# A change to a kernel

A Trainium2 kernel in raw Bass for eight cores. Each change is traced through the code before it is run; then its result is given, and at the end why.

## The inputs

From the reference program:

~~~python
kernel_name = 'mk_recurrent_d1_jaxref_1024_638c44'
def setup_inputs(seed: int = 0):
    np.random.seed(seed)
    _w = jnp.asarray
    def _L0_attn_setup():
        import jax, jax.numpy as jnp
        import numpy as np
        D_MODEL = 1024
        N_HEADS = 16
        def get_freqs(seq, n_dim):
            inv = 1.0 / 10000.0 ** (jnp.arange(0, n_dim, 2, dtype=jnp.float32) / n_dim)
            pos = jnp.arange(seq, dtype=jnp.float32)
            return pos[:, None] * inv[None, :]
        def rope(x, freq):
            xf = x.astype(jnp.float32)
            x1 = xf[..., 0::2]
            x2 = xf[..., 1::2]
            cos = jnp.cos(freq)[None, :, None, :]
            sin = jnp.sin(freq)[None, :, None, :]
            r1 = x1 * cos - x2 * sin
            r2 = x1 * sin + x2 * cos
            out = jnp.stack([r1, r2], axis=-1).reshape(x.shape)
            return out.astype(x.dtype)
        key = jax.random.key(seed)
        k1, k2, k3, k4, k5 = jax.random.split(key, 5)
        batch, seq = (2, 2048)
        x = jax.random.normal(k1, (batch, seq, D_MODEL), dtype=jnp.float16)
        scale = jnp.float16(0.02)
        qw = jax.random.normal(k2, (D_MODEL, D_MODEL), dtype=jnp.float16) * scale
        kw = jax.random.normal(k3, (D_MODEL, D_MODEL), dtype=jnp.float16) * scale
        vw = jax.random.normal(k4, (D_MODEL, D_MODEL), dtype=jnp.float16) * scale
        ow = jax.random.normal(k5, (D_MODEL, D_MODEL), dtype=jnp.float16) * scale
        return {'x': x, 'qw': qw, 'kw': kw, 'vw': vw, 'ow': ow}
    _L0_attn_in = _L0_attn_setup()
    def _L0_ffn_setup():
        import jax, jax.numpy as jnp
        import numpy as np
        K = 2
        key = jax.random.key(seed)
        k1, k2, k3, k4 = jax.random.split(key, 4)
        B, S, D, E, O = (4, 2048, 1024, 8, 1024)
        x = jax.random.normal(k1, (B, S, D), dtype=jnp.float32)
        Wg = jax.random.normal(k2, (E, D), dtype=jnp.float32) * 0.02
        We = jax.random.normal(k3, (E, O, D), dtype=jnp.float32) * (1.0 / np.sqrt(D))
        be = jax.random.normal(k4, (E, O), dtype=jnp.float32) * 0.01
        return {'x': x, 'Wg': Wg, 'We': We, 'be': be}
    _L0_ffn_in = _L0_ffn_setup()
    _d = {
        "L0_attn_x": _L0_attn_in["x"],
        "L0_attn_qw": _L0_attn_in["qw"],
        "L0_attn_kw": _L0_attn_in["kw"],
        "L0_attn_vw": _L0_attn_in["vw"],
        "L0_attn_ow": _L0_attn_in["ow"],
        "L0_ffn_Wg": _L0_ffn_in["Wg"],
        "L0_ffn_We": _L0_ffn_in["We"],
        "L0_ffn_be": _L0_ffn_in["be"],
    }
    _x0 = _d["L0_attn_x"]
    _d["L0_attn_x"] = jax.random.normal(jax.random.fold_in(jax.random.key(seed), 1), (16, 2048, 1024), dtype=_x0.dtype)
    del _x0
    return _d
~~~

## The kernel

This version passes the check below. Parts that the changes do not touch are left out, as marked.

~~~python
import contextlib
import numpy as np
import concourse.bass as bass
import concourse.mybir as mybir
from concourse.bass_utils import run_bass_kernel_spmd
F32 = mybir.dt.float32
F16 = mybir.dt.float16
I32 = mybir.dt.int32
ALU = mybir.AluOpType
AF = mybir.ActivationFunctionType
AX = mybir.AxisListType
NCORE = 8
D = 1024
S = 2048
NSEQ = 2
T = NSEQ * S
NT = T // 128
NTS = S // 128
NH = 16
HD = 64
NCH = 8
NE = 8
NQG = 4
NG = T // 512
NSLOT = T * 2 // 128 + NE - 1
NROW = NSLOT * 128
EPS16 = float(np.float16(1e-5))
NHP = NH // 2
VP = 192
XG = 4
NGRP = (NSLOT + XG - 1) // XG
SC = 1.0 / 32.0
# ... lines 33 to 63 stand in the diff
for _lo in (0, 4):
    QK += [(g, pr) for g in range(GA, NG) for pr in range(_lo, _lo + 4)]
USE = [8 * i for i in range(GA)] + [8 * GA + 4 * i for i in range(6)]
# ... lines 67 to 71 left out
def _turn(slot, pos, t, gated=True):
    TURNS.setdefault((slot, pos), []).append((t, gated))
    if gated:
# ... lines 75 to 102 left out
for _i, _g in enumerate((1,) + STAT_ORDER):
    for _t in range(4 * _g, 4 * _g + 4):
        RC[_t] = 5 + _i
TURN_SEQ = [(t, True) for t in range(4)]
# ... lines 107 to 114 left out
GATE_SEQ = [t for g in GATE_ORDER for t in range(4 * g, 4 * g + 4)]
# ... lines 116 to 131 left out
N = len(STEPS)
NI = N // 2
# ... lines 134 to 136 left out
def make_plan():
# ... lines 138 to 144 left out
    def qk_atoms(gps):
        return [("qk", (gp, ab, c)) for gp in gps for ab in range(2)
                for c in range(NCH)]
    for i, g in enumerate(range(GA, NG)):
        front += v_atoms(g)
        front += qk_atoms(range(8 * GA + 4 * i, 8 * GA + 4 * i + 4))
    front += qk_atoms(range(8 * GA + 12, 64))
    front.append(("fdone", 0))
# ... lines 153 to 171 stand in the diff
        lastu[4 * (hu // NHP) + qg] = u
    def load(n):
        w = 512 - first_col(STEPS[n][3], STEPS[n][4])
# ... lines 175 to 178 left out
    for i in range(NI):
# ... lines 180 to 182 left out
        act.append(a0 + a1 + (1.7 if tail else 0.0))
        pe.append(p0 + p1)
    quota = [0.0] * NI
    def spread(lo_i, hi_i, n):
        lo, hi = 0.0, 20.0
        for _ in range(60):
            lam = (lo + hi) / 2
            got = sum(max(0.0, (lam * act[i] - pe[i]) / 0.216)
                      for i in range(lo_i, hi_i))
            lo, hi = (lam, hi) if got < n else (lo, lam)
        for i in range(lo_i, hi_i):
# ... lines 194 to 200 stand in the diff
    g_last = False
    credit = 0.0
    seen = set()
    a_next = 0
# ... lines 205 to 211 stand in the diff
    gated = []
    zs_at = {}
# ... lines 214 to 238 stand in the diff
        plan.append((kind, j))
        if kind in ("half0", "begin"):
# ... lines 241 to 271 stand in the diff
    def act_ops(i, most):
        done = 0
        for x in list(gated):
            k, stage, at = x
            if stage == 3:
                if at < i:
                    plan.append(("zs", k))
                    zs_at[k] = i
                    gated.remove(x)
                    try_gather(i)
            elif at < i or stage > 0:
# ... lines 283 to 289 stand in the diff
        if due_x is not None:
            plan.append(("tailx", due_x))
            due_x = None
        act_ops(i, 4 if len(gated) > 3 else 2)
        if i < NI:
            credit += quota[i]
        while credit >= 1.0 and (units or open_) and i < NI:
# ... lines 297 to 327 left out
    try_aload(NI)
    k = NI + 1
    while units or open_:
# ... lines 331 to 334 left out
            try_aload(k)
            continue
        put(k, open_.pop(0))
# ... lines 338 to 349 stand in the diff
for _kind, _j in PLAN:
    _u = unit_of(_kind, _j)
    if _u is not None and _u not in UID:
# ... lines 353 to 360 stand in the diff
        MOE_N[_j[:2]] = len(MOE_N)
def bank(*u):
    return UID[u] % 2, UID[u] // 2
def build_nc():
    nc = bass.Bass("TRN2", target_bir_lowering=False)
    x_h = nc.dram_tensor("x_c", [T, D], F16, kind="ExternalInput").ap()
    qw_h = nc.dram_tensor("qw", [D, D], F16, kind="ExternalInput").ap()
    kw_h = nc.dram_tensor("kw", [D, D], F16, kind="ExternalInput").ap()
    vw_h = nc.dram_tensor("vw", [D, D], F16, kind="ExternalInput").ap()
    ow_h = nc.dram_tensor("ow", [D, D], F16, kind="ExternalInput").ap()
    wg_h = nc.dram_tensor("wg", [NE, D], F32, kind="ExternalInput").ap()
# ... lines 372 to 380 left out
    out_h = nc.dram_tensor("out_c", [T, D], F32, kind="ExternalOutput").ap()
    we16 = nc.dram_tensor("we16", [16, 128, NE * 512], F16,
                          kind="Internal").ap()
    q_sp = nc.dram_tensor("q_sp", [NSEQ, 4, 2, 128, S], F16,
                          kind="Internal").ap()
    k_sp = nc.dram_tensor("k_sp", [NSEQ, 4, 2, 128, S], F16,
                          kind="Internal").ap()
    v_sp = nc.dram_tensor("v_sp", [NSEQ, NHP, 128, NTS, VP], F16,
                          kind="Internal").ap()
# ... lines 390 to 396 stand in the diff
            nc.sbuf_tensor(name, shape, dt))[:]
        AR = sbt("AR", [128, 102400], F16)
        ar0 = nc.sbuf_base - 204800
        def c16(off, cols):
            return AR[:, off // 2:off // 2 + cols]
        def c32(off, cols):
            return AR[:, off // 2:off // 2 + 2 * cols].bitcast(F32)
# ... lines 404 to 431 left out
        kT = [c16(65536, 2048), c16(79872, 2048)]
        qT = [c16(69632, 2048), c16(83968, 2048)]
        vS = [c16(73728, NTS * VP), c16(88064, NTS * VP)]
        expb = [c16(94208 + 2048 * i, 1024) for i in range(4)]
        att = [c16(102400 + 1024 * i, 512) for i in range(2)]
        wmTs = c16(104448, 256)
        at2 = [c32(196608 + 2048 * i, 512) for i in range(2)]
        lnb = c32(200704, 512)
        rb = c32(202752, 512)
        xsT = [c16(188416, 4096), c16(180224, 4096)]
# ... lines 442 to 460 stand in the diff
        cap = sbt("cap", [128, 128], F16)
        wgT = sbt("wgT", [128, NCH * 24], F16)
# ... lines 463 to 470 stand in the diff
        r8 = [sbt("r8_%d" % i, [128, 8], F32) for i in range(8)]
        rts = sbt("rts", [1, NSLOT + 1], F32)
        warm = sbt("warm", [128, 4], F32)
        bst = sbt("bst", [128, 48], F32)
        mv = sbt("mv", [128, 2 * NT], F32)
        mvh = sbt("mvh", [128, 2 * NT], F16)
        mneg = sbt("mneg", [128, NT], F32)
        s16 = sbt("s16", [128, NT], F16)
        r16 = sbt("r16", [128, NT], F16)
        rcp = sbt("rcp", [128, NT], F32)
# ... lines 481 to 489 left out
        w132 = sbt("w132", [128, NT], F32)
        w232 = sbt("w232", [128, NT], F32)
# ... lines 492 to 494 left out
        PC6 = ctx.enter_context(nc.psum_tensor("PC6", [128, 512], F32))[:]
        PC7 = ctx.enter_context(nc.psum_tensor("PC7", [128, 512], F32))[:]
        PCs = [PC6, PC7]
        t6 = PC6.bitcast(F16)
        t7 = PC7.bitcast(F16)
        one = lambda n: ctx.enter_context(nc.semaphore(n))
        ring = lambda n, k: [one("%s%d" % (n, i)) for i in range(k)]
# ... lines 502 to 506 left out
        s_zer, s_one, s_cap, s_von = (one("s_zer"), one("s_one"),
                                      one("s_cap"), one("s_von"))
        s_wgs, s_wgp, s_wgt = one("s_wgs"), one("s_wgp"), one("s_wgt")
        s_bn, s_xc, s_rc, s_xn = (one("s_bn"), one("s_xc"), one("s_rc"),
                                  one("s_xn"))
        s_s16, s_sqr = one("s_s16"), one("s_sqr")
        s_tp, s_tev = one("s_tp"), one("s_tev")
        s_gate, s_gev, s_v, s_vev = (one("s_gate"), one("s_gev"),
                                     one("s_v"), one("s_vev"))
        s_qk, s_rope, s_add = one("s_qk"), one("s_rope"), one("s_add")
        s_rv, s_msk, s_cnt, s_route = (one("s_rv"), one("s_msk"),
# ... lines 518 to 530 stand in the diff
                                          one("s_pve"))
        s_ln, s_rb, s_att = one("s_ln"), one("s_rb"), one("s_att")
        s_cmb, s_sig, s_zs, s_ot = (one("s_cmb"), ring("s_sig", 3),
                                    one("s_zs"), one("s_ot"))
        s_mm, s_ev = ring("s_mm", 2), ring("s_ev", 2)
        d3 = lambda a: a.rearrange("q (t e) -> q t e", e=8)
        bc = lambda a: a.unsqueeze(2).broadcast_to([128, NT, 8])
        pair = lambda a, lo, hi: a.rearrange("q (hh c) -> q hh c",
                                             hh=2)[:, :, lo:hi]
        rows = lambda t: slice(t * 128, (t + 1) * 128)
# ... lines 541 to 553 left out
            b = 2 if g == 6 else (0 if g == 7 else g % 2)
            return xnT[b][:, c * 512:(c + 1) * 512]
        def ev(e, *u):
# ... lines 557 to 565 stand in the diff
            for t in range(1, 4):
                e.dma_start(xtile(t), x_h[rows(t), :]).then_inc(sx0[t], 16)
# ... lines 568 to 605 left out
            for kind, j in PLAN:
# ... lines 607 to 623 left out
                elif kind == "wm" and j[0] == 1:
                    for hf in range(2):
# ... lines 626 to 630 left out
                        ).then_inc(swm, 16)
# ... lines 632 to 650 left out
                elif kind == "moe" and j[2] == NCH - 1:
                    t, half = j[0], j[1]
                    n = MOE_N[(t, half)]
                    if t % XG == XG - 1 or t == NSLOT - 1:
                        x = half * NGRP + t // XG + 2
                        b, k = bank("moe", t, half)
                        e.wait_ge(s_mm[b], k + 1)
# ... lines 658 to 664 stand in the diff
                        e.dma_start(wcol[x][:, :], we16[x, :, :]
                                    ).then_inc(swe, 16)
# ... lines 667 to 696 stand in the diff
        def load_x(e, g):
            e.dma_start(
                xn[:, 4 * g * D:4 * (g + 1) * D].rearrange(
# ... lines 700 to 740 left out
        def load_xs(e, x):
            g = x % NGRP
            n = min(XG * 128, NROW - g * XG * 128)
# ... lines 744 to 747 left out
        def load_a(e, a):
            b, gi = a % 2, A_GROUP[a]
            s, tg = gi // 4, gi % 4
            last = max(u for u, un in enumerate(UNITS)
                       if un[1] // NHP == s and un[2] == tg)
# ... lines 753 to 761 stand in the diff
                        ).then_inc(saT[b], 16)
        def gpsimd_prog(e):
# ... lines 764 to 766 left out
            e.dma_start(be16s[0:8, :], be_h[:, :]).then_inc(sbe, 16)
# ... lines 768 to 785 left out
            bound = e.to_reg(NROW - 1)
            e.wait_ge(s_pos, 1)
            e.wait_ge(szf, 16)
            for t in range(NT):
                for pi in (pos1i, pos2i):
                    e.indirect_dma_start(
# ... lines 792 to 795 left out
                        bounds_check=bound, oob_is_err=False
                    ).then_inc(ssc[t // 4], 16)
            e.wait_ge(s_zix, 1)
            for x in range(NE):
                e.indirect_dma_start(
# ... lines 801 to 804 left out
                    bounds_check=bound, oob_is_err=False
# ... lines 806 to 818 left out
            ev(e, "tr", 31, 0)
            cast_in(4)
            ev(e, "v", 31, 0)
            ev(e, "v", 31, 1)
# ... lines 823 to 826 left out
            ev(e, "qk", 51, 0)
            ev(e, "qk", 51, 1)
# ... lines 829 to 842 stand in the diff
                    ev(e, "moe", NSLOT - 1, 1)
                    for i in range(4):
                        e.wait_ge(sys_[i], 16 * len(range(i, 2 * NSLOT, 4)))
# ... lines 846 to 874 stand in the diff
        def vector_prog(e):
            e.memset(ones16[:, :], 1.0).then_inc(s_one)
# ... lines 877 to 885 left out
            def centre(lo, hi):
# ... lines 887 to 896 left out
                e.tensor_scalar(s16[:, lo:hi], mk[:, 1, :], EPS16, None,
                                op0=ALU.add).then_inc(s_s16)
                e.wait_ge(s_bn, nb[0])
                for t in range(lo, hi):
                    e.tensor_scalar(xtile(t), xtile(t), mneg[:, t:t + 1],
                                    None, op0=ALU.add).then_inc(s_xc)
# ... lines 903 to 914 left out
            def gate_sum(q):
                g = GATE_ORDER[q]
                e.wait_ge(s_gate, 4 * (q + 1))
                e.tensor_reduce(
# ... lines 919 to 921 left out
                    axis=AX.X, op=ALU.add).then_inc(s_gev)
            def turned_by(gp, ab, PG):
                src = PG.unsqueeze(1).broadcast_to([128, 2, 512])
# ... lines 925 to 941 left out
            def rope(gp):
                PG = PA if gp % 2 == 0 else PB
# ... lines 944 to 957 left out
            e.tensor_copy(wgs[0:8, 0:D], wgf[0:8, :]).then_inc(s_wgs)
# ... lines 959 to 962 left out
            e.tensor_copy(wgs[0:8, D:2 * D], wgr[0:8, :]).then_inc(s_wgs)
# ... lines 964 to 975 left out
            def done(ins):
# ... lines 977 to 980 left out
            def top(lg, oh, vmax, sel):
# ... lines 982 to 1008 left out
            def place():
# ... lines 1010 to 1039 left out
                for oh, pi, pf in ((oh1, pos1i, w1t), (oh2, pos2i, w2t)):
# ... lines 1041 to 1048 left out
                    else:
                        e.tensor_copy(pi[:, :], pf[:, :]).then_inc(s_pos)
# ... lines 1051 to 1072 left out
                done(e.tensor_reduce(
                    rts[0:1, 0:NSLOT],
                    rte[0:1, :].rearrange("q (i e) -> q i e", e=8),
                    axis=AX.X, op=ALU.add))
                e.wait_ge(s_rv, nv[0])
                done(e.tensor_scalar(rts[0:1, 0:NSLOT], rts[0:1, 0:NSLOT],
                                     float(NE - 1), 512.0, op0=ALU.min,
                                     op1=ALU.mult))
                e.wait_ge(s_rv, nv[0])
# ... lines 1082 to 1091 stand in the diff
                                ).then_inc(s_w)
                e.wait_ge(s_w, 1)
                e.reciprocal(w1t[:, :], dent[:, :]).then_inc(s_w)
# ... lines 1095 to 1099 left out
                e.tensor_copy(w132[:, :], w116[:, :]).then_inc(s_w)
                e.wait_ge(s_w, 6)
                e.tensor_copy(w232[:, :], w216[:, :]).then_inc(s_w)
                e.tensor_tensor(d3(wm32[:, :]), d3(oh1), bc(w132[:, :]),
                                op=ALU.mult).then_inc(s_w)
                e.wait_ge(s_w, 8)
                e.tensor_tensor(d3(l2a[:, :]), d3(oh2), bc(w232[:, :]),
                                op=ALU.mult).then_inc(s_w)
# ... lines 1108 to 1129 left out
            e.tensor_scalar(cap[:, :], tri[:, :], 65504.0, None,
                            op0=ALU.mult).then_inc(s_cap)
# ... lines 1132 to 1134 left out
            for kind, j in PLAN:
                if kind == "tr":
# ... lines 1137 to 1139 left out
                    e.tensor_copy(xnT_of(t), (t6, t7)[b].rearrange(
                        "p (c n) -> p c n", c=NCH)).then_inc(s_ev[b])
                elif kind == "v" and j[2] == NCH - 1:
# ... lines 1143 to 1150 left out
                    ).then_inc(s_ev[b])
                elif kind == "qk" and j[2] == NCH - 1:
# ... lines 1153 to 1157 left out
                    turned_by(gp, ab, PCs[b]).then_inc(s_ev[b])
# ... lines 1159 to 1162 left out
                elif kind == "wm":
# ... lines 1164 to 1166 left out
                    e.tensor_copy(wmTs[:, 128 * hf:128 * hf + 128],
                                  (t6, t7)[b][:, 0:128]).then_inc(s_ev[b])
# ... lines 1169 to 1192 left out
                elif kind == "moe" and j[2] == NCH - 1:
                    t, half = j[0], j[1]
                    b, k = bank("moe", t, half)
# ... lines 1196 to 1198 left out
                    if n >= 4:
                        e.wait_ge(sys_[n % 4], 16 * (n // 4))
                    e.wait_ge(s_mm[b], k + 1)
# ... lines 1202 to 1248 stand in the diff
                                  for t in range(4 * g, 4 * g + 4)])}
            def root(lo, hi):
                e.wait_ge(s_s16, RC[lo])
# ... lines 1252 to 1259 left out
            def turned():
                t, gated = TURN_SEQ[ti[0]]
                ti[0] += 1
                e.wait_ge(s_tp, ti[0])
                src = t6.rearrange("p (c n) -> p c n", c=NCH)
                if t < 16 or not gated:
                    e.copy(xnT_of(t), src).then_inc(s_tev)
# ... lines 1267 to 1269 left out
            def v_out(i):
                g, tt, half = i // 8, (i // 2) % 4, i % 2
# ... lines 1272 to 1320 left out
            for kind, j in PLAN:
# ... lines 1322 to 1348 left out
                elif kind == "act":
                    k, stage = j
                    y1, y2 = y1b[y1_slot(k)], y2b[y2_slot(k)]
                    if stage == 0:
                        e.wait_ge(s_cmb, CMB_N[k])
                        e.activation(y2[:, :], y1[:, :], AF.Exp,
                                     scale=-1.0).then_inc(s_sig[0])
                    elif stage == 1:
                        e.wait_ge(s_sig[0], CMB_N[k])
                        e.activation(y2[:, :], y2[:, :], AF.Ln,
                                     bias=1.0).then_inc(s_sig[1])
                    else:
                        e.wait_ge(s_sig[1], CMB_N[k])
                        e.activation(y2[:, :], y2[:, :], AF.Exp,
                                     scale=-1.0).then_inc(s_sig[2])
        def tensor_prog(e):
            ti = [0]
            turn_no = {}
            def turn():
                t, gated = TURN_SEQ[ti[0]]
# ... lines 1369 to 1378 left out
            def gate(t):
                q, tt = GATE_SEQ.index(t) // 4, t % 4
# ... lines 1381 to 1430 left out
            for slot in range(GA):
                for p in range(16):
                    if p < 8 and slot > 0:
                        v_half(4 * slot + p // 2, p % 2)
                    elif p >= 8:
# ... lines 1436 to 1441 left out
                        PG = PA if gp % 2 == 0 else PB
# ... lines 1443 to 1472 left out
            def unit(kind, a, half):
                b, k = bank(kind, a, half)
                if k > 0:
                    e.wait_ge(s_ev[b], k)
                elif b == 0:
                    e.wait_ge(s_tev, len(TURN_SEQ))
                else:
                    e.wait_ge(s_zix, 1)
                return b
            reg = rv = None
            for kind, j in PLAN:
# ... lines 1484 to 1564 left out
                elif kind == "moe":
                    t, half, c = j
                    if c == 0:
# ... lines 1568 to 1571 left out
                        elif t == 0:
                            e.wait_ge(swe, 128)
# ... lines 1574 to 1582 left out
                    tt = t % XG
                    mi = e.matmul(
                        PCs[b][:, :],
                        xb[:, c * 512 + tt * 128:c * 512 + (tt + 1) * 128],
# ... lines 1587 to 1590 left out
                    if c == NCH - 1:
                        mi.then_inc(s_mm[b])
# ... lines 1593 to 1622 stand in the diff
                                  c * 512 + (tt + 1) * 128],
                        owS[:, c * D + half * 512:
                            c * D + (half + 1) * 512],
# ... lines 1626 to 1685 left out
    return out.reshape(16, S, D).astype(np.float32, copy=False)
~~~

## The check

Each version is built for the chip and then run in the instruction-level simulator with its race detector on. The run must end, and the outputs must be finite and agree with the reference within bounds. A version can fail by a data race, a semaphore race, a deadlock, NaN or inf, wrong values, a read of memory that it has not written, or a refusal by the build. The simulator fills memory that was never written with NaN and refuses most reads of bytes that still belong to an earlier tile. The race detector takes semaphore waits and drains, with what follows from them, as order. Queue order serves between TensorE's matmuls and transposes, except in the row-tile case below; on another engine it does not order a compute instruction's write after an earlier compute instruction's read, whatever the distance. It also counts as data races, when nothing orders them, two engines on one PSUM bank and 32-partition quadrant, reads included; two matmuls from different row tiles of one tiling mode into one bank and quadrant; and two Pool instructions in which different Q7 cores both read or both write the same 16 partitions, the cores being counted from each operand's start partition. A wait on an engine's compute instruction covers its earlier compute instructions. Most reads of SBUF or PSUM bytes last written under another tensor's name are refused, padding included.

## Change 1, to the kernel above

~~~diff
--- before.py
+++ after.py
@@ -33,31 +33,45 @@
 GA = 5
 POOL_ADDS = 28
 FRONT_TO = 100
-OUT_FROM = 284
-OA_IN = 9
+OUT_FROM = 278
+OA_IN = 12
 LAND = 5
-LAST_ITEMS = 4
-ITEMS = ([(t, (0,)) for t in range(NTS)] + [(t, (1,)) for t in range(NTS)]
-         + [(t, (0, 1)) for t in range(NTS, NT)])
+LAST_ITEMS = 8
+ITEMS = [(t, 0) for t in range(NTS)]
+A_GROUP = [0, 1, 2, 3]
+A_LAST = [3, 7, 11, 15]
+for _g in range(NQG):
+    ITEMS += [(t, 1) for t in range(4 * _g, 4 * _g + 4)]
+    A_LAST.append(len(ITEMS) - 1)
+    ITEMS += [(t + NTS, half) for t in range(4 * _g, 4 * _g + 4)
+              for half in range(2)]
+    A_LAST.append(len(ITEMS) - 1)
+    A_GROUP += [_g, _g + NQG]
 NIT = len(ITEMS)
-NHALF = 2 * NTS
-NY1H, NY2H, NYF = 13, 7, 6
-A_GROUP = (0, 1, 2, 3, 0, 1, 2, 3, 4, 5, 6, 7)
+A_OF = [next(a for a in range(12) if k <= A_LAST[a]) for k in range(NIT)]
+STASH = [k for k in range(NIT) if ITEMS[k][0] >= NTS and ITEMS[k][1] == 0]
+ZQ = [[k for x in zip(range(NTS), STASH) for k in x],
+      [k for k in range(NTS, NIT) if k not in STASH]]
 W_LATE = [2 * c + 1 for c in range(NCH)]
+def z_order(k):
+    return (0, ZQ[0].index(k)) if k in ZQ[0] else (1, ZQ[1].index(k))
 def y1_slot(k):
-    if k < NTS:
-        return k % 7
-    return (k - NTS + 7) % NY1H if k < NHALF else NY1H + (k - NHALF) % NYF
+    ph, n = z_order(k)
+    return 5 + n % 18 if ph else n % 5
 def y2_slot(k):
-    if k < NTS:
-        return k % 3
-    return (k - NTS + 3) % NY2H if k < NHALF else NY2H + (k - NHALF) % NYF
+    ph, n = z_order(k)
+    return 4 + n % 12 if ph else n % 4
+def fa_slot(k):
+    return STASH.index(k) % 6
 def ot_slot(k):
-    return k % 2 if k < NHALF else 2 + (k - NHALF) % 3
+    return k % 2 if k < NTS else 2 + (k - NTS) % 5
 def xt_slot(k):
-    return k % 4 if k < NHALF else 4 + k % 2
-def before(slot, k):
-    return [i for i in range(k) if slot(i) == slot(k)]
+    return k % 2 if k < NTS else 2 + (k - NTS) % 6
+Z_ALL = ZQ[0] + ZQ[1]
+def spills(k):
+    return 1 + len([i for i in before(y1_slot, k, Z_ALL) if i in STASH])
+def before(slot, k, seq=tuple(range(NIT))):
+    return [i for i in seq[:seq.index(k)] if slot(i) == slot(k)]
 def after(slot, k):
     return next((i for i in range(k + 1, NIT) if slot(i) == slot(k)), None)
 QK = [(g, pr) for g in range(GA) for pr in range(8)]
@@ -153,19 +167,18 @@
     def m_unit(j, half):
         return [("moe", (j, half, c)) for c in range(NCH)]
     def o_unit(k):
-        return [("o", (k, half, c)) for half in ITEMS[k][1]
-                for c in range(NCH)]
+        return [("o", (k, c)) for c in range(NCH)]
     moe = [m_unit(j, 0) for j in range(NSLOT)] + [[("half0", 0)]]
+    due = {15 + (56 * k) // OA_IN: k for k in range(OA_IN)}
     for j in range(NSLOT):
         moe.append(m_unit(j, 1))
-        if j >= 18 and (j - 18) % 6 == 0 and (j - 18) // 6 < OA_IN:
-            moe.append(o_unit((j - 18) // 6))
+        if j in due:
+            moe.append(o_unit(due[j]))
     moe.append([("begin", 0)])
     outs = [o_unit(k) for k in range(OA_IN, NIT)]
-    g_units = [[("g", (k, half)) for k in r for half in ITEMS[k][1]]
-               for r in (range(NHALF), range(NHALF, NIT))]
-    n_moe = sum(len(b) for b in moe) + 2 * OA_IN
-    n_outs = sum(len(b) for b in outs) + 2 * NT - 2 * OA_IN
+    g_units = [[("g", k) for k in q] for q in ZQ]
+    n_moe = sum(len(b) for b in moe) + 32
+    n_outs = sum(len(b) for b in outs) + 32
     blocks = [[x] for x in front] + moe + outs
     lastu = {}
     for u, (v, hu, qg, n0, n1) in enumerate(UNITS):
@@ -194,7 +207,7 @@
             quota[i] = max(0.0, (lo * act[i] - pe[i]) / 0.216)
     spread(0, FRONT_TO, len(front))
     spread(FRONT_TO, OUT_FROM, n_moe)
-    spread(OUT_FROM, NI, n_outs - 16 * LAST_ITEMS)
+    spread(OUT_FROM, NI, n_outs - 8 * LAST_ITEMS)
     plan = []
     units = list(blocks)
     open_ = []
@@ -205,7 +218,9 @@
     o_done = -1
     a_at = {}
     y_at = {}
-    y_next = [0, NTS, NHALF]
+    y_todo = [list(q) for q in ZQ]
+    s_todo = list(STASH)
+    s_at = {}
     tb_done = -1
     due_x = None
     due_b = []
@@ -214,25 +229,35 @@
     def try_aload(i):
         nonlocal a_next
         while ("half0" in seen and a_next < len(A_GROUP)
-               and (a_next < 2 or o_done >= 4 * (a_next - 2) + 3)
+               and (a_next < 2 or o_done >= A_LAST[a_next - 2])
                and tb_done >= lastu[A_GROUP[a_next]]):
             plan.append(("aload", a_next))
             a_at[a_next] = i
             a_next += 1
     def try_gather(i):
-        for x, (mark, end) in enumerate((("half0", NTS), ("begin", NHALF),
-                                         ("begin", NIT))):
-            while mark in seen and y_next[x] < end:
-                k = y_next[x]
-                if x == 1 and y_next[0] < NTS:
+        for x, mark in enumerate(("half0", "begin")):
+            while mark in seen and y_todo[x]:
+                k = y_todo[x][0]
+                u1 = before(y1_slot, k, Z_ALL)[-1:]
+                u2 = before(y2_slot, k, Z_ALL)[-1:]
+                if any(u not in zs_at for u in u1 + u2):
                     break
-                if any(u > o_done for u in before(y1_slot, k)[-1:]):
+                if any(u > o_done for u in u1 if u not in STASH):
                     break
-                if any(u not in zs_at for u in before(y2_slot, k)[-1:]):
+                if any(zs_at[u] >= i - 1 for u in u1 if u in STASH):
                     break
                 plan.append(("gather", k))
                 y_at[k] = i
-                y_next[x] += 1
+                y_todo[x].pop(0)
+        while "begin" in seen and s_todo:
+            k = s_todo[0]
+            if any(u > o_done for u in before(fa_slot, k, STASH)[-1:]):
+                break
+            if zs_at.get(k, i) >= i - 1:
+                break
+            plan.append(("sload", k))
+            s_at[k] = i
+            s_todo.pop(0)
     def put(i, atom):
         nonlocal o_done
         kind, j = atom
@@ -241,31 +266,33 @@
             seen.add(kind)
             try_aload(i)
             try_gather(i)
-        if kind == "g" and j[1] == ITEMS[j[0]][1][-1]:
-            gated.append([j[0], 0, i])
-        if kind == "o" and j[1:] == (ITEMS[j[0]][1][-1], NCH - 1):
+        if kind == "g":
+            gated.append([j, 0, i])
+        if kind == "o" and j[1] == NCH - 1:
             o_done = j[0]
             try_gather(i)
     def ready(unit, i):
         if unit[0][0] != "o":
             return True
         k = unit[0][1][0]
-        a = k // 4
+        a = A_OF[k]
+        if k in STASH:
+            return (a in a_at and a_at[a] <= i - 4
+                    and s_at.get(k, i) <= i - 4)
         return (a in a_at and a_at[a] <= i - 4
                 and zs_at.get(k, i) < i)
     def choose(i):
         nonlocal g_last
         if not g_last and len(gated) < 6:
             for q in g_units:
-                if q and y_at.get(q[0][1][0], i) <= i - LAND:
+                if q and y_at.get(q[0][1], i) <= i - LAND:
                     g_last = True
                     return [q.pop(0)]
         g_last = False
-        for x in range(min(3, len(units))):
+        for x in range(min(16, len(units))):
             if ready(units[x], i):
-                if x and units[x][0][0] == "o":
-                    break
-                if any(b[0][0] == "o" for b in units[:x])                         and units[x][0][0] == "begin":
+                if any(b[0][0] == "o" for b in units[:x]) \
+                        and units[x][0][0] in ("begin", "o"):
                     break
                 return units.pop(x)
         return None
@@ -283,7 +310,7 @@
                 while x[1] < 3 and done < most:
                     plan.append(("act", (k, x[1])))
                     x[1], x[2] = x[1] + 1, i
-                    done += len(ITEMS[k][1])
+                    done += 1
     for i in range(NI + 1):
         if i < NI:
             plan.append(("S", i))
@@ -338,12 +365,14 @@
         try_aload(k)
     return plan
 def unit_of(kind, j):
-    if kind in ("v", "qk", "moe", "o"):
+    if kind in ("v", "qk", "moe"):
         return (kind, j[0], j[1])
+    if kind == "o":
+        return (kind, j[0], 0)
     if kind in ("tr", "wm"):
         return (kind, j[0], 0)
     if kind == "g":
-        return (kind, j[0], j[1])
+        return (kind, j, 0)
     return None
 PLAN = make_plan()
 UID = {}
@@ -353,8 +382,8 @@
         UID[_u] = len(UID)
 MOE_N, CMB_N, ZS_N = {}, {}, {}
 for _kind, _j in PLAN:
-    if _kind == "g" and _j[1] == ITEMS[_j[0]][1][-1]:
-        CMB_N[_j[0]] = len(CMB_N) + 1
+    if _kind == "g":
+        CMB_N[_j] = len(CMB_N) + 1
     if _kind == "zs":
         ZS_N[_j] = len(ZS_N) + 1
     if _kind == "moe" and _j[2] == 0:
@@ -390,7 +419,10 @@
     at_sp = nc.dram_tensor("at_sp", [NSEQ, D, S], F16, kind="Internal").ap()
     wmT_sp = nc.dram_tensor("wmT_sp", [NE, T], F16, kind="Internal").ap()
     xs_sp = nc.dram_tensor("xs_sp", [NROW, D], F16, kind="Internal").ap()
-    y_sp = nc.dram_tensor("y_sp", [NROW, D], F32, kind="Internal").ap()
+    y_sp = nc.dram_tensor("y_sp", [2 * NROW, 512], F32,
+                          kind="Internal").ap()
+    zs_sp = nc.dram_tensor("zs_sp", [NTS * 128, 512], F32,
+                           kind="Internal").ap()
     ctx = contextlib.ExitStack()
     with ctx:
         sbt = lambda name, shape, dt: ctx.enter_context(
@@ -442,19 +474,17 @@
         ysb = [c32(172032 + 2048 * i, 512) for i in range(4)]
         owS = c16(0, 8192)
         aT = [c16(32768 + 8192 * i, 4096) for i in range(2)]
-        y1b = ([c32(106496 + 2048 * i, 512) for i in range(7)]
-               + [c32(16384 + 2048 * i, 512) for i in range(6)]
-               + [c32(147456 + 8192 * i, 1024) for i in range(6)])
-        y2b = ([c32(120832, 512)]
-               + [c32(126976 + 2048 * i, 512) for i in range(2)]
-               + [c32(28672 + 2048 * i, 512) for i in range(2)]
-               + [c32(131072 + 2048 * i, 512) for i in range(2)]
-               + [c32(151552 + 8192 * i, 1024) for i in range(6)])
-        ot = ([c32(139264 + 2048 * i, 512) for i in range(2)]
-              + [c32(49152 + 4096 * i, 1024) for i in range(3)])
-        xt = ([c16(143360 + 1024 * i, 512) for i in range(4)]
-              + [c16(61440 + 2048 * i, 1024) for i in range(2)])
-        wmT2 = [c16(122880, S)[0:8, :], c16(135168, S)[0:8, :]]
+        y1b = ([c32(106496 + 2048 * i, 512) for i in range(5)]
+               + [c32(147456 + 2048 * i, 512) for i in range(18)])
+        y2b = ([c32(116736 + 2048 * i, 512) for i in range(4)]
+               + [c32(16384 + 2048 * i, 512) for i in range(8)]
+               + [c32(131072 + 2048 * i, 512) for i in range(4)])
+        fab = [c32(184320 + 2048 * i, 512) for i in range(6)]
+        ot = ([c32(124928 + 2048 * i, 512) for i in range(2)]
+              + [c32(49152 + 2048 * i, 512) for i in range(5)])
+        xt = ([c16(129024 + 1024 * i, 512) for i in range(2)]
+              + [c16(59392 + 1024 * i, 512) for i in range(6)])
+        wmT2 = c16(139264, T)[0:8, :]
         tri = sbt("tri", [128, 128], F16)
         idn = sbt("idn", [128, 128], F16)
         ones16 = sbt("ones16", [128, 128], F16)
@@ -463,8 +493,7 @@
         be16s = sbt("be16s", [8, D], F16)
         pos1i = sbt("pos1i", [128, NT], I32)
         pos2i = sbt("pos2i", [128, NT], I32)
-        hix = [[sbt("hix%d%d" % (x, h), [128, NT], I32) for h in range(2)]
-               for x in range(2)]
+        hix = [sbt("hix%d" % x, [128, NT], I32) for x in range(2)]
         eidx = sbt("eidx", [1, NSLOT + 1], I32)
         tili = sbt("tili", [128, 8], I32)
         zidx = sbt("zidx", [128, 8], I32)
@@ -518,13 +547,13 @@
                                        one("s_cnt"), one("s_route"))
         s_pos, s_zix = one("s_pos"), one("s_zix")
         s_edt, s_w, s_wm = one("s_edt"), one("s_w"), one("s_wm")
-        swm, swm2, sow, swe = (one("swm"), ring("swm2_", 2), one("sow"),
-                               one("swe"))
+        swm, swm2, sow, swe = one("swm"), one("swm2"), one("sow"), one("swe")
         ssc, swe2 = ring("ssc", 8), one("swe2")
         skv, sat = ring("skv", 2), ring("sat", 2)
         sxs, sys_, sy = (ring("sxs", 2), ring("sys", 4),
-                         ring("sy", NY2H + NYF))
-        saT, sxt, so = ring("saT", 2), ring("sxt", 6), ring("so", 5)
+                         ring("sy", 16))
+        saT, sxt, so = ring("saT", 2), ring("sxt", 8), ring("so", 7)
+        ssp, sfa = ring("ssp", 5), ring("sfa", 6)
         s_hix = one("s_hix")
         s_sc, s_ex, s_cau, s_pv, s_pve = (one("s_sc"), one("s_ex"),
                                           one("s_cau"), one("s_pv"),
@@ -557,9 +586,8 @@
             b, k = bank(*u)
             e.wait_ge(s_ev[b], k + 1)
         def item(k):
-            t, halves = ITEMS[k]
-            c0 = 512 * halves[0]
-            return t, halves, slice(c0, c0 + 512 * len(halves))
+            t, half = ITEMS[k]
+            return t, half, slice(512 * half, 512 * half + 512)
         def sync_prog(e):
             e.dma_start(xtile(0), x_h[rows(0), :]).then_inc(sx0[0], 16)
             e.dma_start(idn[:, :], idn_h[:, :]).then_inc(sidn, 16)
@@ -658,7 +686,7 @@
                         if x < 2 * NGRP:
                             load_xs(e, x)
                     ev(e, "moe", t, half)
-                    e.dma_start(y_sp[rows(t), half * 512:half * 512 + 512],
+                    e.dma_start(y_sp[rows(half * NSLOT + t), :],
                                 ysb[n % 4][:, :]).then_inc(sys_[n % 4], 16)
                     if half == 0 and t % 6 == 2 and t // 6 < NCH:
                         x = W_LATE[t // 6]
@@ -667,30 +695,41 @@
                 elif kind == "half0":
                     ev(e, "moe", NSLOT - 1, 0)
                     e.wait_ge(swm, 32)
-                    e.dma_start(wmT2[0], wmT_sp[:, 0:S]
-                                ).then_inc(swm2[0], 16)
-                    for k in range(4):
+                    e.dma_start(wmT2[0:8, :], wmT_sp[:, :]
+                                ).then_inc(swm2, 16)
+                    for k in range(2):
                         load_xt(e, k)
                 elif kind == "begin":
                     ev(e, "moe", NSLOT - 1, 1)
-                    e.dma_start(wmT2[1], wmT_sp[:, S:T]
-                                ).then_inc(swm2[1], 16)
-                    for k in range(NHALF, NHALF + 2):
+                    for k in range(NTS, NTS + 6):
                         load_xt(e, k)
-                elif kind == "o" and j[1:] == (ITEMS[j[0]][1][-1], NCH - 1):
+                elif kind == "zs" and j in STASH:
+                    e.wait_ge(s_zs, ZS_N[j])
+                    e.dma_start(zs_sp[rows(ITEMS[j][0] - NTS), :],
+                                y1b[y1_slot(j)][:, :]
+                                ).then_inc(ssp[y1_slot(j)], 16)
+                elif kind == "sload":
+                    fb = fa_slot(j)
+                    for u in before(fa_slot, j, STASH)[-1:]:
+                        ev(e, "o", u, 0)
+                    e.wait_ge(ssp[y1_slot(j)], 16 * spills(j))
+                    e.dma_start(fab[fb][:, :],
+                                zs_sp[rows(ITEMS[j][0] - NTS), :]
+                                ).then_inc(sfa[fb], 16)
+                elif kind == "o" and j[1] == NCH - 1:
                     k = j[0]
-                    t, halves, cs = item(k)
+                    t, half, cs = item(k)
                     ob = ot_slot(k)
                     e.wait_ge(s_ot, k + 1)
                     e.dma_start(out_h[rows(t), cs], ot[ob][:, :]
                                 ).then_inc(so[ob], 16)
                     if after(xt_slot, k) is not None:
                         load_xt(e, after(xt_slot, k))
-            for ob in range(5):
+            for ob in range(7):
                 e.wait_ge(so[ob], 16 * len([k for k in range(NIT)
                                             if ot_slot(k) == ob]))
         def load_xt(e, k):
-            t, halves, cs = item(k)
+            t, half, cs = item(k)
             xb = xt_slot(k)
             e.dma_start(xt[xb][:, :], x_h[rows(t), cs]
                         ).then_inc(sxt[xb], 16)
@@ -753,9 +792,7 @@
             for p in range(2):
                 e.wait_ge(sat[p], 16 * len(range(p, last + 1, 2)))
             if a >= 2:
-                k = 4 * (a - 2) + 3
-                for half in ITEMS[k][1]:
-                    ev(e, "o", k, half)
+                ev(e, "o", A_LAST[a - 2], 0)
             e.dma_start(aT[b].rearrange("k (c q) -> k c q", c=NCH),
                         at_sp[s, :, tg * 512:(tg + 1) * 512].rearrange(
                             "(c k) q -> k c q", k=128)
@@ -829,14 +866,13 @@
             cast_in(12)
             cast_in(14)
             bound2 = e.to_reg(2 * NROW - 1)
-            y_half = y_sp.rearrange("r (h d) -> (r h) d", h=2)
             for kind, j in PLAN:
                 if kind == "half0":
                     ev(e, "moe", NSLOT - 1, 0)
                     e.dma_start(owS.rearrange("k (c n) -> k c n", c=NCH),
                                 ow_h.rearrange("(c k) n -> k c n", k=128)
                                 ).then_inc(sow, 16)
-                    e.wait_ge(s_hix, 4)
+                    e.wait_ge(s_hix, 2)
                     for i in range(4):
                         e.wait_ge(sys_[i], 16 * len(range(i, NSLOT, 4)))
                 elif kind == "begin":
@@ -846,29 +882,31 @@
                 elif kind == "aload":
                     load_a(e, j)
                 elif kind == "gather":
-                    t, halves, cs = item(j)
-                    for u in before(y1_slot, j)[-1:]:
-                        for half in ITEMS[u][1]:
-                            ev(e, "o", u, half)
-                    for u in before(y2_slot, j)[-1:]:
+                    t, half, cs = item(j)
+                    for u in before(y1_slot, j, Z_ALL)[-1:]:
+                        if u in STASH:
+                            e.wait_ge(ssp[y1_slot(u)], 16 * spills(u))
+                        else:
+                            ev(e, "o", u, 0)
+                    for u in before(y2_slot, j, Z_ALL)[-1:]:
                         e.wait_ge(s_zs, ZS_N[u])
                     for x, yb in ((0, y1b[y1_slot(j)]),
                                   (1, y2b[y2_slot(j)])):
-                        if len(halves) == 2:
-                            src, ix, top = y_sp, (pos1i, pos2i)[x], bound
+                        if half == 0:
+                            src, ix = y_sp[0:NROW, :], (pos1i, pos2i)[x]
                         else:
-                            src, ix, top = y_half, hix[x][halves[0]], bound2
+                            src, ix = y_sp, hix[x]
                         e.indirect_dma_start(
                             out=yb[:, :], out_offset=None, in_=src[:, :],
                             in_offset=bass.IndirectOffsetOnAxis(
                                 ap=ix[:, t:t + 1], axis=0),
-                            bounds_check=top, oob_is_err=False
+                            bounds_check=(bound, bound2)[half],
+                            oob_is_err=False
                         ).then_inc(sy[y2_slot(j)], 16)
-                elif kind == "o" and j[1:] == (ITEMS[j[0]][1][-1], NCH - 1):
+                elif kind == "o" and j[1] == NCH - 1:
                     k = j[0]
                     ob, xb = ot_slot(k), xt_slot(k)
-                    for half in ITEMS[k][1]:
-                        ev(e, "o", k, half)
+                    ev(e, "o", k, 0)
                     e.wait_ge(sxt[xb], 16 * (len(before(xt_slot, k)) + 1))
                     e.tensor_add(ot[ob][:, :], ot[ob][:, :], xt[xb][:, :]
                                  ).then_inc(s_ot)
@@ -1082,10 +1120,8 @@
                 e.tensor_copy(eidx[0:1, 0:NSLOT], rts[0:1, 0:NSLOT]
                               ).then_inc(s_route)
                 for x, pf in ((0, w1t), (1, w2t)):
-                    for h in range(2):
-                        e.tensor_scalar(hix[x][h][:, :], pf[:, :], 2.0,
-                                        float(h), op0=ALU.mult, op1=ALU.add
-                                        ).then_inc(s_hix)
+                    e.tensor_scalar(hix[x][:, :], pf[:, :], float(NROW),
+                                    None, op0=ALU.add).then_inc(s_hix)
             def weigh():
                 e.wait_ge(s_edt, 1)
                 e.tensor_scalar(dent[:, :], edt[:, :], 1.0, None, op0=ALU.add
@@ -1202,47 +1238,45 @@
                     e.tensor_copy(ysb[n % 4][:, :], PCs[b][:, :]
                                   ).then_inc(s_ev[b])
                 elif kind == "g":
-                    k, half = j
-                    t, halves, cs = item(k)
-                    b, m = bank("g", k, half)
-                    h0 = 512 * halves.index(half)
-                    hs = slice(h0, h0 + 512)
+                    k = j
+                    t, half, cs = item(k)
+                    b, m = bank("g", k, 0)
                     y1, y2 = y1b[y1_slot(k)], y2b[y2_slot(k)]
-                    if h0 == 0:
-                        e.wait_ge(sy[y2_slot(k)],
-                                  32 * (len(before(y2_slot, k)) + 1))
+                    e.wait_ge(sy[y2_slot(k)],
+                              32 * (len(before(y2_slot, k, Z_ALL)) + 1))
                     e.wait_ge(s_mm[b], m + 1)
                     e.scalar_tensor_tensor(
-                        y1[:, hs], y1[:, hs], w132[:, t:t + 1],
+                        y1[:, :], y1[:, :], w132[:, t:t + 1],
                         PCs[b][:, :], op0=ALU.mult, op1=ALU.add
                     ).then_inc(s_ev[b])
-                    if half == halves[-1]:
-                        for x in halves:
-                            ev(e, "g", k, x)
-                        e.scalar_tensor_tensor(
-                            y1[:, :], y2[:, :], w232[:, t:t + 1],
-                            y1[:, :], op0=ALU.mult, op1=ALU.add
-                        ).then_inc(s_cmb)
+                    ev(e, "g", k, 0)
+                    e.scalar_tensor_tensor(
+                        y1[:, :], y2[:, :], w232[:, t:t + 1],
+                        y1[:, :], op0=ALU.mult, op1=ALU.add
+                    ).then_inc(s_cmb)
                 elif kind == "zs":
                     y1, y2 = y1b[y1_slot(j)], y2b[y2_slot(j)]
                     e.wait_ge(s_sig[2], CMB_N[j])
                     e.tensor_mul(y1[:, :], y1[:, :], y2[:, :]
                                  ).then_inc(s_zs)
-                elif kind == "o" and j[2] == NCH - 1:
-                    k, half = j[0], j[1]
-                    t, halves, cs = item(k)
-                    b, m = bank("o", k, half)
-                    h0 = 512 * halves.index(half)
-                    hs = slice(h0, h0 + 512)
+                elif kind == "o" and j[1] == NCH - 1:
+                    k = j[0]
+                    b, m = bank("o", k, 0)
                     ob = ot_slot(k)
-                    if h0 == 0:
+                    if k in STASH:
+                        fb = fa_slot(k)
+                        zt = fab[fb]
+                        e.wait_ge(sfa[fb], 16 * (
+                            len(before(fa_slot, k, STASH)) + 1))
+                    else:
+                        zt = y1b[y1_slot(k)]
                         e.wait_ge(s_zs, ZS_N[k])
-                        n = len(before(ot_slot, k))
-                        if n >= 1:
-                            e.wait_ge(so[ob], 16 * n)
+                    n = len(before(ot_slot, k))
+                    if n >= 1:
+                        e.wait_ge(so[ob], 16 * n)
                     e.wait_ge(s_mm[b], m + 1)
-                    e.tensor_mul(ot[ob][:, hs], PCs[b][:, :],
-                                 y1b[y1_slot(k)][:, hs]).then_inc(s_ev[b])
+                    e.tensor_mul(ot[ob][:, :], PCs[b][:, :], zt[:, :]
+                                 ).then_inc(s_ev[b])
         def scalar_prog(e):
             XC = {t: i + 1 for i, t in enumerate(
                 list(range(8)) + [t for g in STAT_ORDER
@@ -1593,30 +1627,27 @@
                         e.free_register(e.to_reg(rv * 2))
                         e.free_register(reg)
                 elif kind == "g":
-                    k, half = j
-                    t = ITEMS[k][0]
-                    b = unit("g", k, half)
-                    if k == 0:
+                    k = j
+                    t, half, cs = item(k)
+                    b = unit("g", k, 0)
+                    if k == ZQ[0][0]:
                         e.wait_ge(sbe, 16)
-                        e.wait_ge(swm2[0], 16)
-                    elif k == NHALF and half == 0:
-                        e.wait_ge(swm2[1], 16)
+                        e.wait_ge(swm2, 16)
                     e.matmul(PCs[b][:, :],
-                             wmT2[t // NTS][0:8, (t % NTS) * 128:
-                                            (t % NTS) * 128 + 128],
-                             be16s[0:8, half * 512:(half + 1) * 512],
+                             wmT2[0:8, t * 128:(t + 1) * 128],
+                             be16s[0:8, cs],
                              start=True, stop=True).then_inc(s_mm[b])
                 elif kind == "o":
-                    k, half, c = j
-                    t, halves, cs = item(k)
-                    a, tt = k // 4, t % 4
+                    k, c = j
+                    t, half, cs = item(k)
+                    a, tt = A_OF[k], t % 4
                     if c == 0:
-                        unit("o", k, half)
+                        unit("o", k, 0)
                         if k == 0:
                             e.wait_ge(sow, 16)
-                        if k % 4 == 0 and half == halves[0]:
+                        if a == 0 or k == A_LAST[a - 1] + 1:
                             e.wait_ge(saT[a % 2], 16 * (a // 2 + 1))
-                    b = bank("o", k, half)[0]
+                    b = bank("o", k, 0)[0]
                     mi = e.matmul(
                         PCs[b][:, :],
                         aT[a % 2][:, c * 512 + tt * 128:
~~~

### Trace

1. The hunks, in order.
   - Constants: OUT_FROM, OA_IN=12, LAST_ITEMS. ITEMS becomes 64 half-width items. New A_LAST, A_OF, STASH, ZQ, slot functions and `spills`.
   - Planner: `due`, single-half `o` and `g` units, `y_todo`, `sload` atoms, `A_LAST` in `try_aload`, a 16-deep `choose`.
   - `unit_of` and CMB_N take the new keys.
   - DRAM: y_sp becomes [2*NROW, 512]; zs_sp is new.
   - SBUF: y1b, y2b, fab, ot, xt and wmT2 are laid out again; hix shrinks to two tensors.
   - Semaphores: swm2 single, sy 16, sxt 8, so 7, new ssp 5 and sfa 6.
   - Sync: new y rows, one wmT2 load, spill and reload. Pool: gather sources and waits. Vector, Tensor: one half per item, fab as the `o` operand for stash items.

2. Items by hand. ITEMS 0..15 are (t,0). Then for g=0: 16..19 are (0..3, 1), and 20..27 are (16,0),(16,1),...,(19,1). A_LAST is 3,7,11,15,19,27,31,39,..., and A_GROUP is 0,1,2,3,0,4,1,5,... Item 20 has a=5, group 4, so seq 1, tg 0, with tt=16%4=0. This is right. NIT is 16+48=64, and STASH is the 16 half-0 items of seq 1 (20,22,24,26,32,...). All of ZQ[0] is half 0 and all of ZQ[1] is half 1.

3. Bytes. y1b 0-4: 106496..116736. y2b 0-3: ..124928. ot 0-1: ..129024. xt 0-1: ..131072. y2b 12-15: 131072..139264. wmT2, 4096 fp16: 139264..147456. y1b 5-22: 147456..184320. fab: 184320..196608, where at2 begins. y2b 4-11: 16384..32768, after owS and before aT. ot 2-6: 49152..59392. xt 2-7: 59392..65536, where kT begins. No live pair overlaps. List lengths 23, 16, 6, 7 and 8 match the slot functions.

4. Is any range used before its former tenant is gone? The old code used 106496..131072 and 139264..147456 from `half0`, and 16384..32768, 49152..65536, 131072..139264 and 147456 upward from `begin`. The new layout keeps this partition: phase-0 slots lie only in the first set, phase-1 slots and fab only in the second. ysb (172032..180224) lies under y1b 17-20; Pool at `begin` waits for every `sys_` store. xsT (180224..196608) lies under fab; sync at `begin` waits `ev(e, "moe", NSLOT - 1, 1)`, whose evacuation follows the last matmul. Vector's first write to ot[0] follows an `o` matmul that comes after the half-0 matmuls on TensorE. Closed.

5. y_sp addressing. `rows(half * NSLOT + t)` starts at half*71*128 + 128t, and NROW=9088, so half 1 starts at row NROW. hix is pos+9088, exact in fp32. Half-0 gathers use `y_sp[0:NROW, :]` with offset 0 and bound NROW-1, disjoint from half-1 stores still in flight. Half-1 gathers use bound 2*NROW-1, after `begin`. `s_hix` gets exactly two increments against a wait of 2. Does the later `reciprocal(w1t...)` overwrite pf under the hix read? Its wait on s_w covers the earlier Vector instructions.

6. Spill path. Z position 1 is stash item 20, y1 slot 1. `zs` on Vector increments s_zs; sync waits ZS_N, then stores slot 1 to zs_sp rows 0..127 and increments ssp[1]. Position 6 (item 3) takes slot 1; Pool waits `16 * spills(u)` = 16. Position 11 is stash, slot 1 again, spills=2, after the `o` of item 3. The slot's users alternate, so two spills never share ssp[1] in flight. The Trainium skill says only the full 16 means that the data has landed, and each wait here is on a full multiple.

7. Reload. `sload` waits ssp, then loads fab slot s%6 and increments sfa. Vector waits 16*(earlier uses+1). For s=6 sync waits the `o` of STASH[0], whose s_ev comes from the `tensor_mul` that reads fab. zs_sp rows are unique per item. At s=15, slot 3, two earlier uses, the wait is 48. Ordered.

8. y2 and sy. Gather of position n waits s_zs of the slot's previous user; `g` waits 32*(before in Z_ALL + 1). Phases use disjoint slots, 0-3 and 4-15, so removing the old break between phases mixes no counts. The ACT stages keep CMB order, since `gated` is served front to back and the budget cuts off later items first.

9. Can the plan stall? Position 5 (stash 2) needs the `o` of item 0, already gathered. Position 6 needs stash 0's zs older than i-1. `try_gather` runs only on zs, `o` end and marks, so might the last call come too early? Items 1 and 2 sit at positions 2 and 4, with zs after stash 0's, and their `o` ends call it again. At the end of phase 0, position 31 needs item 13, position 26, which is not blocked by it. Sload for stash 15 is needed near item 62, with many calls in between. Phase 1 at n=18 needs the `o` of ZQ[1][0]=16, gathered long before.

10. `choose` looks 16 deep, but a later `o` or `begin` does not pass a blocked `o`, and moe units are always ready, so moe and mark order hold. `due` gives distinct j from 15 to 66, below 71. The final loop's lines 331 to 334 are left out.

11. Engine deadlock? Spill, sload and gather each wait only on events earlier in PLAN: zs is appended before them, and `o_done` is set after the last `o` atom. load_a waits A_LAST[a-2], which `try_aload` has required. The PE saT wait for item 20 is at k == A_LAST[4]+1, value 16*(5//2+1)=48, the third load of buffer 1 (a=1,3,5). Right.

12. xt and ot. Sync loads items 0,1 at `half0` and 16..21 at `begin`, then the next same-slot item after s_ot, which covers Pool's read. The `so` waits use per-slot counts, and the final loop covers seven.

13. wmT2 now loads all 4096 columns after swm 32; the old second half relied on no further store. The `g` of item 0 is first (ZQ[0][0]) and waits swm2 16. Operands are [8,128] and [8,512], in one bank.

14. Legality: the `o` multiply reads one PSUM and one SBUF operand. Pool touches only SBUF. hix takes less SBUF than before. Semaphores grow by 17; the total cannot be formed from the printed lines.

15. Forecast: no fault was found. The riskiest access is Pool's gather into a y1 slot whose spill store may still be reading; `e.wait_ge(ssp[y1_slot(u)], 16 * spills(u))` closes it. What remains is planner progress in unprinted lines. A pass is expected.

Verdict before the run: it passes the check (chance of passing: 83 in 100).

### Result

The version passed the check. It also gave the right result on a Trainium2 chip.

## Why change 1 passed

A near version deadlocked:

~~~text
DeadlockException: Deadlock detected!
simulate(): machine quiescent with 5 timeline(s) still parked — deadlock:
  Core 0: SP waits for an instruction of its own.
  Core 0: SP is stuck at I-19344 (EventSemaphore, just after kernel.py:733): ssp1 (Sem218) is 48 and must be >= 64. SP I-19400 (DMACopy, kernel.py:704) would add 16, but comes 56 instructions after this wait, on the same engine.
  Core 0: PE is stuck at I-16733 (EventSemaphore, just before kernel.py:1637): s_ev0 (Sem245) is 135 and must be >= 136. DVE I-2605 (TensorTensor, kernel.py:1279) would add 1, but comes 2 instructions after I-2603, where DVE is stuck; 40 more instructions would add to it.
[cut]
~~~

From that version to this one:

~~~diff
--- before.py
+++ after.py
@@ -69,4 +69,6 @@
     return k % 2 if k < NTS else 2 + (k - NTS) % 6
 Z_ALL = ZQ[0] + ZQ[1]
+def spills(k):
+    return 1 + len([i for i in before(y1_slot, k, Z_ALL) if i in STASH])
 def before(slot, k, seq=tuple(range(NIT))):
     return [i for i in seq[:seq.index(k)] if slot(i) == slot(k)]
@@ -251,4 +253,6 @@
             k = s_todo[0]
             if any(u > o_done for u in before(fa_slot, k, STASH)[-1:]):
+                break
+            if zs_at.get(k, i) >= i - 1:
                 break
             plan.append(("sload", k))
@@ -709,8 +713,5 @@
                     for u in before(fa_slot, j, STASH)[-1:]:
                         ev(e, "o", u, 0)
-                    if j == STASH[0]:
-                        for i in range(5):
-                            e.wait_ge(ssp[i], 16 * len(
-                                [k for k in STASH if y1_slot(k) == i]))
+                    e.wait_ge(ssp[y1_slot(j)], 16 * spills(j))
                     e.dma_start(fab[fb][:, :],
                                 zs_sp[rows(ITEMS[j][0] - NTS), :]
@@ -885,7 +886,5 @@
                     for u in before(y1_slot, j, Z_ALL)[-1:]:
                         if u in STASH:
-                            e.wait_ge(ssp[y1_slot(u)], 16 * (1 + len(
-                                [i for i in before(y1_slot, u, Z_ALL)
-                                 if i in STASH])))
+                            e.wait_ge(ssp[y1_slot(u)], 16 * spills(u))
                         else:
                             ev(e, "o", u, 0)
~~~

The weakest place is the spill and reload of the second sequence's first halves. SP issues both: the `zs` atom stores a `y1b` slot to `zs_sp`, and the `sload` atom waits on `ssp` before reading it back. SP runs in order, so an `sload` wait may count only spills that stand earlier in PLAN.

Two lines keep that. The planner has `if zs_at.get(k, i) >= i - 1:` with a break, so an item's `zs` atom precedes its `sload`. The wait is `e.wait_ge(ssp[y1_slot(j)], 16 * spills(j))`, which counts spills up to this item's own.

The near version lacked both. At `STASH[0]` it waited for every spill of all five slots. Stash items sit at odd positions of `ZQ[0]`, so the stash items in slot 1 are those at positions 1, 11, 21 and 31: four spills, 64. The message shows `ssp1` at 48 and names the missing 16 as an SP DMACopy 56 instructions later on SP itself, likely the spill of position 31, item 62. DVE and PE stop behind it; DVE is likely at the wait for a reload. The rule, that an engine cannot pass a wait which only its own later instruction feeds, comes from the message.

Counts on one `ssp` semaphore stay exact, because Pool's gather for the item between two spills of a slot waits for the earlier one.

The trace in hindsight. The forecast was right. Step 11 decided it: spill, `sload` and gather wait only on events earlier in PLAN. It gave "zs is appended before them" without quoting the `zs_at` guard that ensures this for `sload`; steps 6 and 7 had the counts.

Step 4 is false in "xsT (180224..196608) lies under fab": `fab` starts at 184320, and 180224..184320 is `y1b` slots 21 and 22. Pool's wait at `begin`, `ev(e, "moe", NSLOT - 1, 1)`, covers those slots.

Step 5 rests on the unprinted call order of `place` and `weigh`, and steps 9 and 10 on unprinted planner lines. The passing run settles those doubts for the build and the simulator; the separate chip run gave the right result. The passing run also settles step 14's semaphore total.

To carry over. When one queue both spills and reloads buffers, check for each reload wait that every increment it counts is issued earlier on that queue, counting spills per slot, and that the planner places the item's spill before its reload.
